# A change to a kernel

A Trainium2 kernel in raw Bass. Each change is traced through the code before it is run; then its result is given, and at the end why.

## The inputs

The reference program's inputs, by name, type and shape:

~~~text
L0_attn_a_x: float32 [32, 256, 128]
L0_attn_a_Wq: float32 [128, 128]
L0_attn_a_Wk: float32 [128, 128]
L0_attn_a_Wq2: float32 [128, 128]
L0_attn_a_Wk2: float32 [128, 128]
L0_attn_a_Wv: float32 [128, 128]
L0_attn_a_Wproj: float32 [128, 128]
L0_attn_b_W_charge: float32 [1, 128]
L0_attn_b_b_charge: float32 [1]
L0_attn_b_W_shell: float32 [64, 128]
L0_attn_b_b_shell: float32 [64]
L0_attn_b_omega: float32 [32, 64]
L0_attn_b_rff_bias: float32 [32]
L0_attn_b_W_combine: float32 [64, 320]
L0_attn_b_W_v: float32 [128, 128]
L0_attn_b_b_v: float32 [128]
L0_attn_b_W_out: float32 [128, 128]
L0_attn_b_b_out: float32 [128]
L0_attn_b_log_temp: float32 []
L0_ffn_centroids: float32 [8, 128]
L0_ffn_ln_g: float32 [128]
L0_ffn_ln_b: float32 [128]
L0_ffn_w1: float32 [8, 128, 512]
L0_ffn_b1: float32 [8, 512]
L0_ffn_w2: float32 [8, 512, 128]
L0_ffn_b2: float32 [8, 128]
~~~

## The kernel

This version passes the check below. Parts that the changes do not touch are left out, as marked.

~~~python
import math
from contextlib import ExitStack
import concourse.bass as bass
from concourse import mybir
F32 = mybir.dt.float32
BF16 = mybir.dt.bfloat16
I32 = mybir.dt.int32
U32 = mybir.dt.uint32
U16 = mybir.dt.uint16
ALU = mybir.AluOpType
ACT = mybir.ActivationFunctionType
AX = mybir.AxisListType
P = 128
D = 128
B, T = 32, 256
TOKENS = B * T
TILES = TOKENS // P
PER = T // P
# ... lines 19 to 25 left out
SHELL, RFF, ORDER = 64, 32, 4
# ... lines 27 to 43 left out
        self.eng, self.sem, self.n = eng, sem, 0
# ... lines 45 to 50 left out
    def sem(name):
        used.append(nc.alloc_semaphore(name))
        return used[-1]
# ... lines 54 to 114 left out
            sp.wait_ge(ident_loaded, 16)
        @block.vector
        def _(dve):
            for q in range(loads):
                dve.wait_ge(loaded[q], 16)
                for n in range(q * TILES // loads, (q + 1) * TILES // loads):
                    dve.bn_stats(k["halves"][:, n, :], k["x"][:, n, :]).then_inc(measured, 1)
def statistics(nc, sem, k, tag, twice=False):
    with ExitStack() as ctx:
        def sb(name, shape, dt=F32):
            return ctx.enter_context(nc.sbuf_tensor(f"{name}_{tag}", shape, dt))
        halves = k["halves"]
        moment = sb("moment", [P, TILES])
        gap = sb("gap", [P, TILES])
        gap2 = sb("gap2", [P, TILES])
        var = sb("var", [P, TILES])
        std = sb("std", [P, TILES])
        msum = sb("msum", [P, TILES])
        eps = sb("eps", [P, 1])
        step = sem(f"stat_step_{tag}")
        var_done = sem(f"var_done_{tag}")
        std_done = sem(f"std_done_{tag}")
        with nc.Block() as block:
            @block.vector
            def _(dve):
                link = Chain(dve, step)
                link(dve.memset(eps[:], EPS))
                link(dve.tensor_tensor(moment[:], halves[:, :, 2], halves[:, :, 5], ALU.add))
                link(dve.tensor_tensor(gap[:], halves[:, :, 1], halves[:, :, 4], ALU.subtract))
                link(dve.tensor_tensor(msum[:], halves[:, :, 1], halves[:, :, 4], ALU.add))
                link(dve.tensor_tensor(gap2[:], gap[:], gap[:], ALU.mult))
                dve.scalar_tensor_tensor(var[:], gap2[:], D / 4.0, moment[:], ALU.mult, ALU.add).then_inc(var_done, 1)
                dve.wait_ge(std_done, 1)
                link(dve.reciprocal(k["rstd"][:], std[:]))
                link(dve.scalar_tensor_tensor(k["shift"][:], msum[:], -0.5, k["rstd"][:], ALU.mult, ALU.mult))
                if twice:
                    link(dve.tensor_tensor(gap[:], var[:], k["rstd"][:], ALU.mult))
                    link(dve.tensor_tensor(var[:], gap[:], k["rstd"][:], ALU.mult))
                    dve.tensor_scalar(k["rstd_1"][:], k["rstd"][:], 1.0, None, ALU.add).then_inc(var_done, 1)
                    dve.wait_ge(std_done, 2)
                    link(dve.reciprocal(gap2[:], std[:]))
                    link(dve.tensor_tensor(k["rstd_2"][:], k["rstd"][:], gap2[:], ALU.mult))
                    link(dve.tensor_tensor(k["shift_2"][:], k["shift"][:], gap2[:], ALU.mult))
            @block.scalar
            def _(act):
                act.wait_ge(step, 1)
                for n in range(2 if twice else 1):
                    act.wait_ge(var_done, n + 1)
                    if n:
                        act.wait_ge(step, 9)
                    act.activation(std[:], var[:], ACT.Sqrt, bias=eps[:], scale=1.0 / D).then_inc(std_done, 1)
def attention_a(nc, sem, d, k):
    QUADS = H // 4
    HALVES = QUADS // 2
    KINDS = 2
    STEPS = 3 * HALVES
    GROUPS = [(0, 1, 0), (1, 1, 0), (0, 1, 1), (1, 1, 1), (0, 0, 0), (0, 0, 1)]
    LAG = 3
    DIAGONAL = [n for n, (keys, queries, half) in enumerate(GROUPS) if keys == queries]
    MASKS = len(DIAGONAL)
    ROOMS = 3
    with ExitStack() as ctx:
        def sb(name, shape, dt=F32):
            return ctx.enter_context(nc.sbuf_tensor(f"{name}_aa", shape, dt))
        def ps(name, shape):
            return ctx.enter_context(nc.psum_tensor(f"{name}_aa", shape, F32))
        w_qk = sb("w_qk", [P, 2, QUADS, KINDS, 32])
        w_v = sb("w_v", [P, D])
        w_proj = sb("w_proj", [P, D])
        rope = sb("rope", [P, PER, 2, DH])
        causal = sb("causal", [P, P])
        own = sb("own", [P, 4])
        xn = sb("xn", [P, PER, D])
        xn_t = sb("xn_t", [P, T])
        straight = sb("straight", [P, PER, 4 * H, DH])
        crossed = sb("crossed", [P, PER, 4 * H, DH])
        roped = sb("roped", [P, PER, 2, HALVES, P])
        q_t = [sb(f"q_t{i}", [P, HALVES, 4, T]) for i in range(2)]
        k_t = [sb(f"k_t{i}", [P, HALVES, T]) for i in range(2)]
        v = [sb(f"v{i}", [P, PER, QUADS * (4 * 32 + DH)]) for i in range(2)]
        first = [sb(f"first{i}", [P, 2, 4 * P]) for i in range(2)]
        patt = [sb(f"patt{i}", [P, 2, 4, P]) for i in range(LAG)]
        z_t = sb("z_t", [P, T])
        p_first = [ps(f"p_first{i}", [P, 512]) for i in range(2)]
        p_second = [ps(f"p_second{i}", [P, 512]) for i in range(ROOMS)]
        p_turn = ps("p_turn", [P, 512])
        p_misc = ps("p_misc", [P, 512])
        p_z = ps("p_z", [P, 512])
        weights = sem("aa_weights_loaded")
        cleared = sem("aa_values_cleared")
        own_done = sem("aa_own_rows_done")
        xn_done = sem("aa_xn_done")
        xt_done = sem("aa_xt_done")
        xt_copied = sem("aa_xt_copied")
        v_done = sem("aa_v_done")
        v_copied = sem("aa_v_copied")
        proj_done = sem("aa_projections_done")
# ... lines 212 to 218 stand in the diff
        first_copied = sem("aa_first_scores_copied")
        patt_done = sem("aa_pattern_done")
        masked = sem("aa_masked")
        z_done = sem("aa_z_done")
        z_copied = sem("aa_z_copied")
        y_done = sem("aa_y_done")
        x_added = sem("aa_x_added")
        measured = sem("aa_x_measured")
        def plan(eng, turn):
            turn(0, 0, 3)
            with eng.Fori(0, (B - 4) // 2) as i:
                for par in range(2):
                    turn(2 * i + 1 + par, 1 - par, 3)
            turn(B - 3, 1, 2)
            turn(B - 2, 0, 1)
            turn(B - 1, 1, 0)
        def at(n, count=1):
            return slice(n, n + count) if isinstance(n, int) else bass.ds(n, count)
        def later(g):
            return not isinstance(g, int) or g > 0
        with nc.Block() as block:
            @block.sync
            def _(sp):
                for s in range(4):
                    side, kind = s // 2, s % 2
                    sp.dma_start(w_qk[:, side, :, kind, :], d["w_qk"][:, s, :].rearrange("p (q e) -> p q e", q=QUADS)).then_inc(weights, 16)
                sp.dma_start(w_v[:], d["w_v_t"]).then_inc(weights, 16)
                sp.dma_start(w_proj[:], d["w_proj_t"]).then_inc(weights, 16)
                sp.dma_start(rope[:], d["c_rope"]).then_inc(weights, 16)
                sp.dma_start(causal[:], d["c_causal"]).then_inc(weights, 16)
            @block.gpsimd
            def _(pool):
                for t in v:
                    pool.memset(t[:], 0.0).then_inc(cleared, 1)
                pool.wait_ge(weights, 128)
                def add(g, t):
                    pool.wait_ge(terms_done, 3 * (PER * g + t + 1))
                    if later(g):
                        pool.wait_ge(turned, 2 * g)
                    pool.tensor_tensor(roped[:, t, :, :, :].rearrange("p s h e -> p (s h e)"), straight[:, t, :, :].rearrange("p s e -> p (s e)"),
                                       crossed[:, t, :, :].rearrange("p s e -> p (s e)"), ALU.add).then_inc(roped_done, 1)
                def mask(g, n):
                    for b in range(2):
                        pool.wait_ge(patt_done, 2 * (STEPS * g + n) + b + 1)
                        pool.tensor_tensor(patt[n % LAG][:, b, :, :], patt[n % LAG][:, b, :, :], causal[:, None, :].broadcast_to([P, 4, P]),
                                           ALU.mult).then_inc(masked, 1)
                add(0, 0)
                add(0, 1)
                add(1, 0)
                def turn(g, par, more):
                    if more:
                        add(g + 1, 1)
                    for n in DIAGONAL:
                        mask(g, n)
                    if more >= 2:
                        add(g + 2, 0)
                plan(pool, turn)
            @block.scalar
            def _(act):
                def normalise(g):
                    if later(g):
                        act.wait_ge(xt_done, g)
                    for t in range(PER):
                        n = PER * g + t
                        act.activation(xn[:, t, :], k["x"][:, at(n), :].rearrange("p a e -> p (a e)"), ACT.Identity,
                                       bias=k["shift"][:, at(n)], scale=k["rstd"][:, at(n)]).then_inc(xn_done, 1)
                def copy_xt(g):
                    act.wait_ge(xt_done, g + 1)
                    if later(g):
                        act.wait_ge(v_done, g)
                    act.activation(xn_t[:], p_misc[:, 0:T], ACT.Identity).then_inc(xt_copied, 1)
                def copy_v(g, par):
                    act.wait_ge(v_done, g + 1)
                    for t in range(PER):
                        spread = v[par][:, t, :].rearrange("p (q r) -> p q r", q=QUADS)[:, :, 0:4 * 32]
# ... lines 294 to 302 stand in the diff
                    act.wait_ge(turned, 2 * g + 2)
                    act.activation(k_t[par][:], p_turn[:, :].rearrange("p (h q) -> p h q", h=HALVES), ACT.Identity).then_inc(k_copied, 1)
                def copy_first(g, n):
                    for b in range(2):
                        unit = 2 * (STEPS * g + n) + b
                        act.wait_ge(first_done, unit + 1)
                        if later(g) or n >= 2:
                            act.wait_ge(patt_done, unit - 3)
                        act.activation(first[n % 2][:, b, :], p_first[b][:], ACT.Identity).then_inc(first_copied, 1)
                def copy_z(g):
                    act.wait_ge(z_done, STEPS * (g + 1))
                    if later(g):
                        act.wait_ge(y_done, g)
                    act.activation(z_t[:], p_z[:, 0:T], ACT.Identity).then_inc(z_copied, 1)
                act.wait_ge(own_done, 1)
                normalise(0)
                copy_xt(0)
# ... lines 320 to 326 stand in the diff
                def turn(g, par, more):
                    copy_first(g, 0)
# ... lines 329 to 343 stand in the diff
                    copy_first(g, 5)
                    if more >= 3:
                        normalise(g + 3)
                plan(act, turn)
                copy_z(B - 1)
            @block.vector
            def _(dve):
                dve.tensor_reduce(own[:], k["ident"][:].rearrange("p (r j e) -> p j r e", r=4, j=4), AX.XY, ALU.add).then_inc(own_done, 1)
                dve.wait_ge(weights, 128)
                def rotate(g, t):
                    dve.wait_ge(proj_done, PER * g + t + 1)
                    if later(g):
                        dve.wait_ge(roped_done, PER * (g - 1) + t + 1)
                    src = p_turn[:, :].rearrange("p (s e) -> p s e", e=DH)
                    dve.tensor_tensor(straight[:, t, :, :], src, rope[:, t, 0, None, :].broadcast_to([P, 4 * H, DH]),
                                      ALU.mult).then_inc(terms_done, 1)
                    for a in range(2):
                        here, there = slice(a * DH // 2, (a + 1) * DH // 2), slice((1 - a) * DH // 2, (2 - a) * DH // 2)
                        dve.tensor_tensor(crossed[:, t, :, there], src[:, :, here], rope[:, t, 1, None, here].broadcast_to([P, 4 * H, DH // 2]),
                                          ALU.mult).then_inc(terms_done, 1)
                def product(g, n):
                    for b in range(2):
                        unit = 2 * (STEPS * g + n) + b
                        dve.wait_ge(first_copied, unit + 1)
                        dve.wait_ge(second_done, unit + 1)
                        if b == 0 and (later(g) or n >= LAG):
# ... lines 370 to 375 stand in the diff
                    dve.scalar_tensor_tensor(xs, p_misc[:, 0:T].rearrange("p (t e) -> p t e", t=PER), 1.0 / (DH * DH),
                                             xs, ALU.mult, ALU.add).then_inc(x_added, 1)
                    dve.wait_ge(x_added, g + 1)
                    for t in range(PER):
                        dve.bn_stats(k["halves"][:, at(PER * g + t), :].rearrange("p a s -> p (a s)"),
# ... lines 381 to 386 stand in the diff
                    if more:
                        rotate(g + 1, 1)
                    product(g, 1)
                    product(g, 2)
# ... lines 391 to 396 stand in the diff
                        rotate(g + 2, 0)
                plan(dve, turn)
                add_x(B - 1)
            @block.tensor
            def _(pe):
                pe.wait_ge(weights, 128)
                def turn_xn(g):
# ... lines 404 to 409 stand in the diff
                def projection(g, t):
                    pe.wait_ge(xt_copied, g + 1)
                    if t:
                        pe.wait_ge(terms_done, 3 * (PER * g + 1))
                    elif later(g):
                        pe.wait_ge(k_copied, g)
                    for c in range(4):
                        mm = pe.matmul(p_turn[32 * c:32 * c + 32, :], xn_t[:, t * P + 32 * c:t * P + 32 * c + 32],
                                       w_qk[:].rearrange("p s q n e -> p (s q n e)"), start=True, stop=True)
# ... lines 419 to 426 stand in the diff
                                           xn_t[:, t * P + 32 * c:t * P + 32 * c + 32], w_v[:], start=True, stop=True)
                    mm.then_inc(v_done, 1)
# ... lines 429 to 435 stand in the diff
                            mm = pe.transpose(p_turn[:, at_col:at_col + P], roped[:, t, side, half, :], k["ident"][:])
                    mm.then_inc(turned, 1)
                def scores(g, par, n):
# ... lines 439 to 445 stand in the diff
                    for kind in range(KINDS):
                        for b in range(2):
                            rows = slice(32 * (2 * b + kind), 32 * (2 * b + kind) + 32)
                            if kind and (later(g) or unit + b > 2):
                                pe.wait_ge(patt_done, unit + b - 2)
                            out = p_second[(2 * n + b) % ROOMS] if kind else p_first[b]
                            pe.matmul(out[:], k_t[par][rows, half, keys * P:(keys + 1) * P],
                                      q_t[par][rows, half, :, queries * P:(queries + 1) * P],
                                      start=True, stop=True).then_inc(second_done if kind else first_done, 1)
                def z(g, par, n):
                    keys, queries, half = GROUPS[n]
                    if keys == queries:
                        pe.wait_ge(masked, 2 * (MASKS * g + DIAGONAL.index(n) + 1))
                    else:
                        pe.wait_ge(patt_done, 2 * (STEPS * g + n + 1))
                    if n == 0:
                        pe.wait_ge(v_copied, PER * g + PER)
                        if later(g):
                            pe.wait_ge(z_copied, g)
                    for b in range(2):
                        for c in range(4):
                            h = 4 * (2 * half + b) + c
                            begins = n in (0, 4) and b == 0
                            ends = n in (3, 5) and b == 1
                            mm = pe.matmul(p_z[32 * c:32 * c + 32, queries * P:(queries + 1) * P], v[par][:, keys, 32 * h:32 * h + 32],
                                           patt[n % LAG][:, b, c, :], start=begins, stop=ends)
# ... lines 472 to 478 stand in the diff
                                           w_proj[:], start=True, stop=True)
                    mm.then_inc(y_done, 1)
                turn_xn(0)
                projection(0, 0)
                projection(0, 1)
                values(0)
                turn_side(0, 0)
                turn_xn(1)
                turn_side(0, 1)
                projection(1, 0)
                def turn(g, par, more):
                    scores(g, par, 0)
                    if later(g):
                        z(g - 1, 1 - par, 4)
                    if more:
                        projection(g + 1, 1)
# ... lines 495 to 516 stand in the diff
                        projection(g + 2, 0)
                plan(pe, turn)
                z(B - 1, 1, 4)
                z(B - 1, 1, 5)
                output(B - 1)
def normalise_for_experts(nc, sem, d, k, norm_rows, layer):
    tag = f"n{layer}"
    steps = TILES // GROUP
    NB = 4
    with ExitStack() as ctx:
        def sb(name, shape, dt=F32):
            return ctx.enter_context(nc.sbuf_tensor(f"{name}_{tag}", shape, dt))
        def ps(name):
            return ctx.enter_context(nc.psum_tensor(f"{name}_{tag}", [P, 512], F32))
        k = {**k, "rstd_2": sb("rstd_2", [P, TILES]), "shift_2": sb("shift_2", [P, TILES])}
        statistics(nc, sem, k, tag, twice=True)
        norm = [sb(f"norm{i}", [P, GROUP, D]) for i in range(NB)]
        norm_t = [sb(f"norm_t{i}", [P, GROUP, P]) for i in range(2)]
        scores = sb("scores", [P, E, TILES])
        flip = sb("flip", [P, E, TILES], I32)
        key = sb("key", [P, E, TILES], I32)
        p_t = [ps(f"p_t{i}") for i in range(2)]
        p_sc = ps("p_sc")
        norm_done = sem(f"norm_done_{tag}")
        stored = [sem(f"norm_stored{i}_{tag}") for i in range(NB)]
        turned = sem(f"turned_{tag}")
        copied = sem(f"turned_copied_{tag}")
        scored = sem(f"scored_{tag}")
        kept = sem(f"scores_kept_{tag}")
        rows = norm_rows.rearrange("(n p) d -> p n d", p=P)
        def plan(eng, turn):
            with eng.Fori(0, steps // NB - 1) as i:
                for b in range(NB):
                    turn(NB * i + b, b, i)
            for b in range(NB):
                turn(steps - NB + b, b, steps // NB - 1)
        def at(n, count=1):
            return slice(n, n + count) if isinstance(n, int) else bass.ds(n, count)
        with nc.Block() as block:
            @block.sync
            def _(sp):
                for counter in (copied, scored):
                    sp.sem_inc(counter, 2)
                for counter in stored:
                    sp.sem_inc(counter, ROOM)
                sp.sem_inc(turned, NB)
                def turn(g, b, i):
                    sp.wait_ge(norm_done, GROUP * g + GROUP)
                    sp.dma_start(rows[:, at(GROUP * g, GROUP), :], norm[b][:]).then_inc(stored[b], 16)
                plan(sp, turn)
                for counter in stored:
                    sp.wait_ge(counter, ROOM + 16 * (steps // NB))
            @block.vector
            def _(dve):
                def turn(g, b, i):
                    dve.wait_ge(stored[b], ROOM + 16 * i)
                    dve.wait_ge(turned, g + 1)
                    for j in range(GROUP):
                        n = GROUP * g + j
                        dve.tensor_scalar(norm[b][:, j, :], k["x"][:, at(n), :].rearrange("p a e -> p (a e)"), k["rstd_2"][:, at(n)],
                                          k["shift_2"][:, at(n)], ALU.mult, ALU.add).then_inc(norm_done, 1)
                plan(dve, turn)
                dve.wait_ge(scored, steps + 2)
                dve.tensor_scalar(scores[:, :, :], p_sc[:, :].rearrange("p (n e) -> p e n", e=E), 0.0, None, ALU.add).then_inc(kept, 1)
                dve.wait_ge(kept, 1)
                dve.tensor_scalar(flip[:], scores[:].bitcast(I32), 31, -2**31, ALU.arith_shift_right, ALU.bitwise_or).then_inc(kept, 1)
                dve.wait_ge(kept, 2)
                dve.tensor_tensor(key[:], scores[:].bitcast(I32), flip[:], ALU.bitwise_xor).then_inc(kept, 1)
                dve.wait_ge(kept, 3)
                dve.tensor_scalar(flip[:], key[:], 16, 0xffff, ALU.arith_shift_right, ALU.bitwise_and).then_inc(kept, 1)
                dve.tensor_scalar(scores[:].bitcast(I32), key[:], 0xffff, None, ALU.bitwise_and).then_inc(kept, 1)
                dve.wait_ge(kept, 5)
                dve.tensor_copy(k["high_key"][:], flip[:]).then_inc(kept, 1)
                dve.tensor_copy(k["low_key"][:], scores[:].bitcast(I32)).then_inc(kept, 1)
            @block.tensor
            def _(pe):
                pe.wait_ge(k["norm_consts"], 16 * 3)
                def turn_rows(g, b):
# ... lines 595 to 598 left out
                    mm.then_inc(turned, 1)
                turn_rows(0, 0)
                def turn(g, b, i):
                    if not isinstance(g, int) or g < steps - 1:
# ... lines 603 to 610 left out
            def _(act):
                act.wait_ge(k["norm_consts"], 16 * 3)
                def turn(g, b, i):
                    act.wait_ge(turned, g + NB + 1)
                    act.wait_ge(scored, g + 1)
                    act.activation(norm_t[b % 2][:], p_t[b % 2][:, :].rearrange("p (j q) -> p j q", j=GROUP),
                                   ACT.Identity, bias=k["bias"][:, 0:1], scale=k["gain"][:, 0:1]).then_inc(copied, 1)
                plan(act, turn)
def experts(nc, sem, d, k, norm_rows, ffn_rows, layer):
# ... lines 620 to 625 left out
    with ExitStack() as ctx:
        def sb(name, shape, dt=F32):
            return ctx.enter_context(nc.sbuf_tensor(f"{name}_{tag}", shape, dt))
        def ps(name):
            return ctx.enter_context(nc.psum_tensor(f"{name}_{tag}", [P, 512], F32))
        digits, weight, before = k["digits"], k["weight"], k["before"]
# ... lines 632 to 729 left out
        def does(e):
            if not isinstance(e, int):
# ... lines 732 to 734 left out
        def list_of(l, par):
            return index[2] if isinstance(l, int) and l == E - 1 else index[par]
# ... lines 737 to 741 left out
        with nc.Block() as block:
            @block.sync
            def _(sp):
                def turn(e, par, half):
                    if isinstance(e, int) and e >= E:
                        return
                    at = bass.ds(e, 1) if not isinstance(e, int) else slice(e, e + 1)
# ... lines 749 to 752 left out
                    if not isinstance(e, int) or e > 1:
# ... lines 754 to 760 left out
            def _(dve):
# ... lines 762 to 776 left out
                def listing(l, par):
# ... lines 778 to 782 left out
                    def slots():
                        dve.wait_ge(chosen_ranked, l + 1)
                        link(dve.tensor_tensor_scan(upto[:], ones_f[:], p_list[:, TILES:2 * TILES], 0.0, ALU.mult, ALU.add))
                        link(dve.tensor_tensor(order[:], upto[:], p_list[:, 0:TILES], ALU.add))
                        link(dve.scalar_tensor_tensor(slot[:], order[:], 1.0, chosen[par][:], ALU.add, ALU.mult))
# ... lines 788 to 799 left out
                    def tiles():
                        if not isinstance(l, int) or l > 0:
                            dve.wait_ge(listed, l)
                        for kind in range(2):
                            dve.tensor_tensor(tile_of[:, kind, :, :], tile_is[:], place[:, kind * SLOTS, None, :].broadcast_to([P, HIGH, TILES]),
                                              ALU.mult).then_inc(tiles_done, 1)
                    def lane_chunk(c):
                        if c == 0 and (not isinstance(l, int) or l > 0):
# ... lines 808 to 814 left out
                    def result():
                        dve.wait_ge(listed, l + 1)
                        if not isinstance(l, int) or 1 < l < E - 1:
                            dve.wait_ge(scatters_seen, l - 1)
                        dve.tensor_scalar(tok_hi[:], p_idx[:, 0:SLOTS], float(P), None, ALU.mult).then_inc(index_done, 1)
# ... lines 820 to 823 left out
                def turn(e, par, half):
# ... lines 825 to 833 left out
                    if isinstance(e, int) and e >= E:
                        return
                    at = bass.ds(e, 1) if not isinstance(e, int) else slice(e, e + 1)
# ... lines 837 to 851 left out
                    link(dve.tensor_tensor(high_of[:], k["high_key"][:, at, :].rearrange("p a n -> p (a n)"), avail[:], ALU.mult))
                    for n in range(PASSES):
# ... lines 854 to 862 left out
                        if n == HALF:
# ... lines 864 to 866 left out
                            link(dve.tensor_scalar(wanted[:], ahead[:], -1.0, float(CAP), ALU.mult, ALU.add))
# ... lines 868 to 873 left out
                        link(dve.scalar_tensor_tensor(passed[:], count[:], wanted[:, 0:1] if low else float(CAP),
                                                      weight[:, HALF + j:HALF + j + 1].broadcast_to([P, CANDS]), ALU.is_ge, ALU.mult,
# ... lines 876 to 882 left out
                        if n == HALF - 1:
                            dve.tensor_scalar(higher[:], high_of[:], high_limit[:, 0:1], None, ALU.is_gt).then_inc(topped, 1)
                            link(dve.scalar_tensor_tensor(low_of[:], high_of[:], high_limit[:, 0:1], low_key, ALU.is_equal, ALU.mult))
                    dve.scalar_tensor_tensor(equal[:], low_key, low_limit[:, 0:1], level[:], ALU.is_equal, ALU.mult).then_inc(marked, 1)
# ... lines 887 to 890 left out
                    link(dve.tensor_scalar(need[:], sure[:], -1.0, float(CAP), ALU.mult, ALU.add))
                    link(dve.tensor_tensor_scan(total[:], ones_f[:], p_rank[:, TILES:2 * TILES], 0.0, ALU.mult, ALU.add))
                    link(dve.tensor_tensor(rank[:], total[:], p_rank[:, 0:TILES], ALU.add))
                    link(dve.scalar_tensor_tensor(within[:], rank[:], need[:, 0:1], equal[:], ALU.is_lt, ALU.mult))
# ... lines 895 to 900 left out
            def _(pe):
                pe.wait_ge(consts, 16 * 6)
                pe.wait_ge(sv, SETUP)
                def turn(e, par, half):
                    seek, lists, compute = does(e)
                    c = e - 2
                    rest = compute and (not isinstance(e, int) or c > 0)
                    def turn_rows(h):
# ... lines 909 to 911 left out
                        if not isinstance(e, int) or c > 0 or h > 0:
# ... lines 913 to 923 left out
                    def down(t, c=c, par=par):
                        pe.wait_ge(gelu_done, 8 * c + (4 if t < 4 else 8))
                        if t % 4 == 0 and (not isinstance(c, int) or c > 0):
# ... lines 927 to 950 left out
                    def rank_chosen(l, lpar):
                        pe.wait_ge(chosen_done, l + 1)
                        if not isinstance(l, int) or l > 0:
# ... lines 954 to 965 left out
                    if isinstance(e, int) and e == E + 1:
# ... lines 967 to 1011 left out
            def _(act):
                act.wait_ge(k["norm_consts"], 16 * 3)
                for n in range(TILES):
                    act.activation(k["x"][:, n, :], k["x"][:, n, :], ACT.Identity, bias=k["shift"][:, n:n + 1],
                                   scale=k["rstd_1"][:, n:n + 1]).then_inc(x_done, 1)
                def turn(e, par, half):
# ... lines 1018 to 1021 left out
                    later = not isinstance(e, int) or c > 0
                    def copy_rows(h):
                        act.wait_ge(rt_done, 2 * c + h + 1)
                        if later:
                            act.wait_ge(up_done, 8 * c)
                        act.activation(rows_t[:, h * 512:(h + 1) * 512], p_t[:], ACT.Identity, bias=k["bias"][:, 0:1],
                                       scale=k["gain"][:, 0:1]).then_inc(rt_copied, 1)
                    def gelu(m):
                        f, h = m % FC, m // FC
                        act.wait_ge(up_done, 8 * c + m + 1)
                        if later:
# ... lines 1033 to 1036 left out
                    def copy_y(h, c, par):
                        act.wait_ge(down_done, 2 * c + h + 1)
                        if isinstance(c, int) and c == E - 1:
                            act.wait_ge(scattered[par], 16 * SLOTS * (half - 1))
                        act.activation(yb[par][:, 4 * h:4 * h + 4, :], p_y[h][:, :].rearrange("p (t n) -> p t n", n=D),
                                       ACT.Identity).then_inc(y_copied, 1)
                    if later:
# ... lines 1044 to 1049 left out
                    if isinstance(e, int) and e == E + 1:
# ... lines 1051 to 1053 left out
            def _(pool):
                pool.wait_ge(consts, 16 * 6)
                def gather(l, lpar, seen):
                    if not isinstance(l, int) or l > 1:
                        pool.wait_ge(rt_done, 2 * l - 2)
                    if not isinstance(l, int) or 1 < l < E - 1:
# ... lines 1060 to 1071 left out
                def turn(e, par, half):
                    _, lists, compute = does(e)
                    if compute and (not isinstance(e, int) or e > 2):
# ... lines 1075 to 1081 left out
                    if isinstance(e, int) and e == E + 1:
# ... lines 1083 to 1122 left out
def attention_b(nc, sem, d, k):
    with ExitStack() as outer:
        def keep(name, shape, dt=F32):
            return outer.enter_context(nc.sbuf_tensor(f"{name}_ab", shape, dt))
        values = keep("values", [P, TILES, D])
        phases = keep("phases", [P, TILES, 2, RFF])
        powers = keep("powers", [P, TILES, NM])
        decay = keep("decay", [P, T])
        features(nc, d, k, sem, values, phases, powers, decay)
        attend(nc, d, k, sem, values, phases, powers, decay)
def features(nc, d, k, sem, values, phases, powers, decay):
    W = FEAT + D
    steps = TILES // GROUP
    with ExitStack() as ctx:
        def sb(name, shape, dt=F32):
            return ctx.enter_context(nc.sbuf_tensor(f"{name}_fe", shape, dt))
# ... lines 1139 to 1169 left out
        turned = [sem(f"fe_turned{i}") for i in range(2)]
# ... lines 1171 to 1182 left out
        def at(n, count=1):
            return slice(n, n + count) if isinstance(n, int) else bass.ds(n, count)
        with nc.Block() as block:
            @block.sync
            def _(sp):
                for counter in (*copied, *turned, *made, ss_done):
# ... lines 1189 to 1202 left out
            def _(pe):
# ... lines 1204 to 1207 left out
                def turn_rows(g, par, i):
# ... lines 1209 to 1212 left out
                    mm.then_inc(turned[par], 1)
                turn_rows(0, 0, 0)
                def turn(g, par, i, more):
                    if more:
# ... lines 1217 to 1225 left out
            def _(act):
# ... lines 1227 to 1229 left out
                link(act.activation(small[1][:], small[0][:], ACT.Exp, scale=-1.0))
                link(act.activation(small[2][:], small[1][:], ACT.Ln, bias=1.0))
                link(act.activation(small[3][:], temp[:], ACT.Relu))
                def normalise(g, par, i):
                    act.wait_ge(turned[par], ROOM + i)
                    for j in range(GROUP):
                        n = GROUP * g + j
                        act.activation(a[par][:, j, :], k["x"][:, at(n), :].rearrange("p a e -> p (a e)"), ACT.Identity,
                                       bias=k["shift"][:, at(n)], scale=k["rstd"][:, at(n)]).then_inc(a_done, 1)
                normalise(0, 0, 0)
                def turn(g, par, i, more):
                    if more:
                        normalise(g + 1, 1 - par, i + par)
                    act.wait_ge(turned[par], ROOM + i + 1)
                    act.wait_ge(made[par], ROOM + i)
                    act.activation(a_t[par][:], p_t[par][:, :].rearrange("p (j q) -> p j q", j=GROUP),
                                   ACT.Identity).then_inc(copied[par], 1)
# ... lines 1247 to 1253 left out
                link(act.activation(phases[:, :, 0, :], size[:], ACT.Sin, bias=quarter[:], scale=-1.0))
                link(act.activation(phases[:, :, 1, :], arg[:], ACT.Sin))
            @block.vector
            def _(dve):
# ... lines 1258 to 1266 left out
                link(dve.tensor_scalar(decay[:], decay[:], small[5][:, 0:1], None, ALU.mult))
                def turn(g, par, i, more):
                    dve.wait_ge(made[par], ROOM + i + 1)
                    for half in range(2):
# ... lines 1271 to 1274 left out
                        dve.tensor_tensor(values[:, part, :], src[:, :, FEAT:W],
# ... lines 1276 to 1279 left out
                    dve.tensor_tensor(sq[:], shell, shell, ALU.mult).then_inc(squared, 1)
# ... lines 1281 to 1286 left out
                link(dve.tensor_tensor(proj[:], feat[:, :, SHELL + 1:FEAT], ss[:, :, None].broadcast_to([P, TILES, RFF]), ALU.mult))
# ... lines 1288 to 1290 left out
                for m in range(1, NM):
                    link(dve.tensor_tensor(powers[:, :, m], powers[:, :, m - 1], charge[:], ALU.mult))
                link(dve.tensor_tensor(powers[:], powers[:], c_mag[:, None, :].broadcast_to([P, TILES, NM]), ALU.mult))
                link(dve.tensor_scalar(turns[:], proj[:], 1.0 / (2 * math.pi), ROUND, ALU.mult, ALU.add))
                link(dve.tensor_scalar(turns[:], turns[:], ROUND, None, ALU.subtract))
                for part in TWO_PI:
                    link(dve.scalar_tensor_tensor(proj[:], turns[:], -part, proj[:], ALU.mult, ALU.add))
                dve.tensor_scalar(arg[:], proj[:], -PI, PI, ALU.max, ALU.min).then_inc(arg_done, 1)
def attend(nc, d, k, sem, values, phases, powers, decay):
    KC = 3
    with ExitStack() as ctx:
        def sb(name, shape, dt=F32):
            return ctx.enter_context(nc.sbuf_tensor(f"{name}_at", shape, dt))
# ... lines 1304 to 1311 left out
        tp_t = [sb(f"tp_t{i}", [P, KC, T]) for i in range(2)]
        phi_t = [sb(f"phi_t{i}", [P, T]) for i in range(2)]
# ... lines 1314 to 1317 left out
        o_t = [sb(f"o_t{i}", [P, T]) for i in range(2)]
# ... lines 1319 to 1350 left out
        def plan(eng, turn):
            turn(0, 0)
            with eng.Fori(0, (B - 4) // 2) as i:
                turn(2 * i + 1, 1)
                turn(2 * i + 2, 0)
            for g in range(B - 3, B):
                turn(g, g % 2)
        def there(g):
            return not isinstance(g, int) or 0 <= g < B
        def at(n, count=1):
            return slice(n, n + count) if isinstance(n, int) else bass.ds(n, count)
        with nc.Block() as block:
# ... lines 1363 to 1375 left out
            def _(pool):
# ... lines 1377 to 1380 left out
                def products(g, par):
                    pool.wait_ge(tpt_done, PER * (g + 1))
                    for t in range(PER):
                        tile = at(PER * g + t)
                        pool.tensor_tensor(tp[par][:, t, 0:NM * 2 * RFF].rearrange("p (m f) -> p m f", m=NM),
                                           phases[:, tile, :, :].rearrange("p a b c -> p a (b c)").broadcast_to([P, NM, 2 * RFF]),
                                           powers[:, tile, :].rearrange("p a m -> p m a").broadcast_to([P, NM, 2 * RFF]),
                                           ALU.mult).then_inc(tp_done, 1)
                def values_and_bias(g, par):
                    pool.wait_ge(o_done, g + 1)
                    pool.tensor_copy(v[par][:], values[:, at(PER * g, PER), :]).then_inc(v_done, 1)
# ... lines 1392 to 1403 left out
            def _(pe):
# ... lines 1405 to 1412 left out
                def combine(g, par):
                    pe.wait_ge(tpt_copied, ROOM + PER * g + PER)
                    pe.wait_ge(phi_copied, ROOM + g)
                    for c in range(KC):
                        mm = pe.matmul(p_phi[:, 0:T], w_comb[:, c, :], tp_t[par][:, c, :], start=(c == 0), stop=(c == KC - 1))
                    mm.then_inc(phi_done, 1)
                def scores(g, par):
# ... lines 1420 to 1423 left out
                    pe.matmul(p_s[par][:, P:2 * P], phi_t[par][:, P:T], phi_t[par][:, 0:P], start=True, stop=True)
                    pe.matmul(p_s[par][:, 2 * P:3 * P], phi_t[par][:, P:T], phi_t[par][:, P:T], start=True, stop=False)
# ... lines 1426 to 1432 left out
                def mix(g, par):
# ... lines 1434 to 1436 left out
                    pe.matmul(p_o[:, 0:T], v[par][:, 0, :], prob_t[par][:, 0:T], start=True, stop=False)
                    pe.matmul(p_o[:, P:T], v[par][:, 1, :], prob_t[par][:, T:384], start=False, stop=True).then_inc(o_done, 1)
# ... lines 1439 to 1460 left out
                output(B - 1, 1)
            @block.scalar
            def _(act):
                def copy_products(g, par):
                    for t in range(PER):
                        act.wait_ge(tpt_done, PER * (g + 2) + t + 1)
                        act.activation(tp_t[par][:, :, t * P:(t + 1) * P], p_tp[t][:, 0:KC * P].rearrange("p (c q) -> p c q", c=KC),
                                       ACT.Identity).then_inc(tpt_copied, 1)
                def copy_phi(g, par):
                    act.wait_ge(phi_done, g + 1)
                    act.wait_ge(s_done, 2 * PER - 2 + g + 1)
                    act.activation(phi_t[par][:], p_phi[:, 0:T], ACT.Identity).then_inc(phi_copied, 1)
# ... lines 1473 to 1480 left out
                def copy_o(g, par):
                    act.wait_ge(o_done, g + 3)
                    act.wait_ge(y_done, 2 * PER - 2 + g + 1)
                    act.activation(o_t[par][:], p_o[:, 0:T], ACT.Identity).then_inc(o_copied, 1)
# ... lines 1485 to 1496 left out
            def _(dve):
                def logits(g, par):
                    wait_apart(dve, s_done, 2 * PER + g + 1, passed)
                    dve.tensor_tensor_reduce(logit[par][:, 0:P], p_s[par][:, 0:P], decay[:, P:T], 1.0, -3.0e38,
                                             ALU.mult, ALU.max, top[par][:, 0:1]).then_inc(l_done, 1)
                    dve.tensor_tensor_reduce(logit[par][:, P:384], p_s[par][:, P:384], decay[:], 1.0, -3.0e38,
                                             ALU.mult, ALU.max, top[par][:, 1:2]).then_inc(l_done, 1)
                    dve.wait_ge(l_done, 2 * PER + 2 * g + 2)
                    dve.tensor_scalar(ntop[par][:], top[par][:], -1.0, None, ALU.mult).then_inc(n_done, 1)
# ... lines 1506 to 1508 left out
                def add(g, par):
# ... lines 1510 to 1514 left out
                    for t in range(PER):
                        xs = k["x"][:, at(PER * g + t), :].rearrange("p a e -> p (a e)")
                        dve.scalar_tensor_tensor(xs, p_y[:, t * D:(t + 1) * D], rmass[par][:, t:t + 1], xs,
                                                 ALU.mult, ALU.add).then_inc(x_done, 1)
# ... lines 1519 to 1530 left out
                add(B - 1, 1)
def _layouts(i):
    import numpy as np
    out = {}
    ws = [np.asarray(i[n]).T for n in ("L0_attn_a_Wq", "L0_attn_a_Wq2", "L0_attn_a_Wk", "L0_attn_a_Wk2")]
    out["w_qk"] = np.stack(ws, 1)
    out["w_v_t"] = np.asarray(i["L0_attn_a_Wv"]).T
    proj_t = np.asarray(i["L0_attn_a_Wproj"]).T.reshape(H // 4, 4, DH, D)
    out["w_proj_t"] = proj_t.transpose(1, 0, 2, 3).reshape(P, D)
    out["centroids_t"] = np.asarray(i["L0_ffn_centroids"]).T
    out["w_shell_t"] = np.asarray(i["L0_attn_b_W_shell"]).T
    out["w_charge_t"] = np.asarray(i["L0_attn_b_W_charge"]).T
    out["w_vb_t"] = np.asarray(i["L0_attn_b_W_v"]).T
    out["w_out_t"] = np.asarray(i["L0_attn_b_W_out"]).T
    out["omega_t"] = np.asarray(i["L0_attn_b_omega"]).T
    out["b_shell_wide"] = np.repeat(np.asarray(i["L0_attn_b_b_shell"])[:, None], P, 1)
    comb = np.zeros((3 * P, P), np.float32)
    comb[:NM * 2 * RFF, :64] = np.asarray(i["L0_attn_b_W_combine"]).T
    out["w_comb_pad"] = comb.reshape(3, P, P).transpose(1, 0, 2)
    return {n: np.ascontiguousarray(a) for n, a in out.items()}
def _constants():
# ... lines 1552 to 1555 left out
    freqs = np.outer(np.arange(T, dtype=np.float32), inv.astype(np.float32)).astype(np.float32)
# ... lines 1557 to 1574 left out
    q, m = np.arange(P)[:, None], np.arange(T)[None, :]
# ... lines 1576 to 1578 left out
    scale = math.sqrt(2.0 / (2 * RFF)) * math.sqrt(math.exp(-0.5))
    mags = [math.sqrt(1.0 / math.factorial(m) + 1e-10) * scale for m in range(NM)]
# ... lines 1581 to 1585 left out
def kernel(**inputs):
# ... lines 1587 to 1596 left out
    handles["out"] = nc.dram_tensor("out", (B, T, D), F32, kind="ExternalOutput").ap()
# ... lines 1598 to 1600 left out
~~~

## The check

Each version is built for the chip and then run in the instruction-level simulator with its race detector on. The run must end, and the outputs must be finite and agree with the reference within bounds. A version can fail by a data race, a semaphore race, a deadlock, NaN or inf, wrong values, a read of memory that it has not written, or a refusal by the build. The simulator fills memory that was never written with NaN and refuses most reads of bytes that still belong to an earlier tile.

## Change 1, to the kernel above

~~~diff
--- before.py
+++ after.py
@@ -212,7 +212,8 @@
         terms_done = sem("aa_rotation_terms_done")
         roped_done = sem("aa_roped_done")
         turned = sem("aa_turned")
-        q_spread = sem("aa_queries_spread")
+        q_spread = sem("aa_even_queries_spread")
+        q_spread_too = sem("aa_odd_queries_spread")
         k_copied = sem("aa_keys_copied")
         first_done = sem("aa_first_scores_done")
         second_done = sem("aa_second_scores_done")
@@ -294,9 +295,9 @@
                         act.activation(spread.rearrange("p q (c w) -> p q c w", c=4)[:, :, :, 0:DH],
                                        p_misc[:, T + t * P:T + (t + 1) * P].rearrange("p (q c e) -> p q c e", q=QUADS, e=DH),
                                        ACT.Identity).then_inc(v_copied, 1)
-                def spread_queries(g, par, pads):
+                def spread_queries(g, par):
                     act.wait_ge(turned, 2 * g + 1)
-                    for j in pads:
+                    for j in range(2):
                         act.activation(q_t[par][:, :, j, :], p_turn[:, :].rearrange("p (h q) -> p h q", h=HALVES), ACT.Identity,
                                        scale=own[:, j:j + 1]).then_inc(q_spread, 1)
                 def copy_keys(g, par):
@@ -320,7 +321,7 @@
                 normalise(1)
                 act.wait_ge(cleared, 2)
                 copy_v(0, 0)
-                spread_queries(0, 0, range(4))
+                spread_queries(0, 0)
                 copy_xt(1)
                 copy_keys(0, 0)
                 normalise(2)
@@ -329,15 +330,14 @@
                     copy_first(g, 1)
                     if later(g):
                         copy_z(g - 1)
+                    if more:
+                        copy_v(g + 1, 1 - par)
                     copy_first(g, 2)
-                    if more:
-                        spread_queries(g + 1, 1 - par, (0, 1))
                     copy_first(g, 3)
                     if more:
-                        spread_queries(g + 1, 1 - par, (2, 3))
+                        spread_queries(g + 1, 1 - par)
                     copy_first(g, 4)
                     if more:
-                        copy_v(g + 1, 1 - par)
                         copy_keys(g + 1, 1 - par)
                     if more >= 2:
                         copy_xt(g + 2)
@@ -370,6 +370,11 @@
                             dve.wait_ge(z_done, STEPS * g + n - LAG + 1)
                         dve.tensor_tensor(patt[n % LAG][:, b, :, :].rearrange("p h q -> p (h q)"), p_second[(2 * n + b) % ROOMS][:],
                                           first[n % 2][:, b, :], ALU.mult).then_inc(patt_done, 1)
+                def spread_queries(g, par):
+                    dve.wait_ge(turned, 2 * g + 1)
+                    for j in range(2, 4):
+                        dve.tensor_scalar(q_t[par][:, :, j, :], p_turn[:, :].rearrange("p (h q) -> p h q", h=HALVES), own[:, j:j + 1], None,
+                                          ALU.mult).then_inc(q_spread_too, 1)
                 def add_x(g):
                     dve.wait_ge(y_done, g + 1)
                     xs = k["x"][:, at(PER * g, PER), :]
@@ -381,6 +386,8 @@
                                      k["x"][:, at(PER * g + t), :].rearrange("p a e -> p (a e)")).then_inc(measured, 1)
                 rotate(0, 0)
                 rotate(0, 1)
+                dve.wait_ge(own_done, 1)
+                spread_queries(0, 0)
                 rotate(1, 0)
                 def turn(g, par, more):
                     product(g, 0)
@@ -391,6 +398,8 @@
                     if later(g):
                         add_x(g - 1)
                     product(g, 3)
+                    if more:
+                        spread_queries(g + 1, 1 - par)
                     product(g, 4)
                     product(g, 5)
                     if more >= 2:
@@ -404,6 +413,8 @@
                     pe.wait_ge(xn_done, PER * g + PER)
                     if later(g):
                         pe.wait_ge(v_copied, PER * g)
+                    if not isinstance(g, int) or g > 2:
+                        pe.wait_ge(x_added, g - 2)
                     for t in range(PER):
                         mm = pe.transpose(p_misc[:, t * P:(t + 1) * P], xn[:, t, :], k["ident"][:])
                     mm.then_inc(xt_done, 1)
@@ -419,8 +430,6 @@
                     mm.then_inc(proj_done, 1)
                 def values(g):
                     pe.wait_ge(xt_copied, g + 1)
-                    if not isinstance(g, int) or g > 1:
-                        pe.wait_ge(x_added, g - 1)
                     for t in range(PER):
                         for c in range(4):
                             mm = pe.matmul(p_misc[32 * c:32 * c + 32, T + t * P:T + (t + 1) * P],
@@ -429,7 +438,8 @@
                 def turn_side(g, side):
                     pe.wait_ge(roped_done, PER * g + PER)
                     if side:
-                        pe.wait_ge(q_spread, 4 * g + 4)
+                        pe.wait_ge(q_spread, 2 * g + 2)
+                        pe.wait_ge(q_spread_too, 2 * g + 2)
                     for half in range(HALVES):
                         for t in range(PER):
                             at_col = (half * PER + t) * P
@@ -439,7 +449,8 @@
                     keys, queries, half = GROUPS[n]
                     unit = 2 * (STEPS * g + n)
                     if n == 0:
-                        pe.wait_ge(q_spread, 4 * g + 4)
+                        pe.wait_ge(q_spread, 2 * g + 2)
+                        pe.wait_ge(q_spread_too, 2 * g + 2)
                         pe.wait_ge(k_copied, g + 1)
                     if later(g) or n > 0:
                         pe.wait_ge(first_copied, unit)
@@ -472,7 +483,7 @@
                     mm.then_inc(z_done, 1)
                 def output(g):
                     pe.wait_ge(z_copied, g + 1)
-                    pe.wait_ge(xt_copied, min(g + 3, B) if isinstance(g, int) else g + 3)
+                    pe.wait_ge(v_copied, PER * min(g + 3, B) if isinstance(g, int) else PER * g + 3 * PER)
                     for t in range(PER):
                         for c in range(4):
                             mm = pe.matmul(p_misc[32 * c:32 * c + 32, t * P:(t + 1) * P], z_t[:, t * P + 32 * c:t * P + 32 * c + 32],
@@ -495,22 +506,22 @@
                     scores(g, par, 1)
                     if later(g):
                         z(g - 1, 1 - par, 5)
+                    if more:
+                        values(g + 1)
                     scores(g, par, 2)
                     if later(g):
                         output(g - 1)
                     z(g, par, 0)
-                    if more:
-                        turn_side(g + 1, 0)
                     scores(g, par, 3)
                     z(g, par, 1)
                     if more:
-                        values(g + 1)
+                        turn_side(g + 1, 0)
                     scores(g, par, 4)
                     z(g, par, 2)
+                    if more >= 2:
+                        turn_xn(g + 2)
                     if more:
                         turn_side(g + 1, 1)
-                    if more >= 2:
-                        turn_xn(g + 2)
                     scores(g, par, 5)
                     z(g, par, 3)
                     if more >= 2:
~~~

### Trace

**Step 1. The hunks in order.**
- Semaphores: `q_spread` is renamed, and `q_spread_too` is added.
- ACT `spread_queries` writes only j = 0, 1 of `q_t[par]`. It reads `p_turn` and `own` and increments `q_spread`.
- ACT prologue: the call loses its argument.
- ACT turn: `copy_v(g+1)` moves before `copy_first(g, 2)`. One spread call stands after `copy_first(g, 3)`.
- DVE gains `spread_queries` for j = 2, 3. It reads `p_turn` and `own`, writes `q_t[par]`, and increments `q_spread_too`.
- DVE prologue: a wait on `own_done` and a spread stand before `rotate(1, 0)`.
- DVE turn: a spread stands after `product(g, 3)`.
- PE `turn_xn` gains `x_added >= g - 2` for g > 2, and `values` loses its `x_added` wait.
- PE `turn_side(…, 1)` and `scores` wait on both spread semaphores.
- PE `output` waits on `v_copied` instead of `xt_copied`.
- PE turn: `values`, `turn_side(…, 0)` and `turn_xn` move.

**Step 2. Is the new DVE operand legal?** `p_turn` viewed as `p (h q)` has 512 columns, giving [P, 2, 256] since T = 256. `q_t[par][:, :, j, :]` is [P, HALVES, T], the same shape. There is one PSUM tensor input, fp32 output to SBUF, and a [P, 1] scalar. VectorE may read that. `own` is written by DVE itself and read after `dve.wait_ge(own_done, 1)`; program order alone does not make such a scalar visible. All four j planes are written: 0 and 1 by ACT, 2 and 3 by DVE.

**Step 3. Spread counts.** Each engine adds 2 per g. For g = 0 the waits ask for 2 and 2, for g = 1 they ask for 4 and 4, and for g = 31 they ask for 64 and 64. Each semaphore has a single incrementing engine, so no foreign increment can meet a wait.

**Step 4. `p_misc`, now serialised differently.** Turn g on PE issues `values(g+1)`, `output(g-1)`, then `turn_xn(g+2)`.
- `values(g+1)` waits `xt_copied >= g+2`, so the ACT read of the transposes is over. `turn_xn(g+1)` had waited `x_added >= g-1`, so `add_x(g-2)` is over too.
- `output(g-1)` waits `v_copied >= 2g+4`, which `copy_v(g+1)` completes.
- `turn_xn(g+2)` waits `x_added >= g`, which `add_x(g-1)` supplies.

For g = 0, `turn_xn(2)` has no output before it and waits `v_copied >= 4`. For g = 1, `output(0)` waits 6 and `turn_xn(3)` waits `x_added >= 1`. Each transition of the bank is closed in these trips.

**Step 5. The tail of `p_misc`.** `output(30)` in turn 31 waits `v_copied >= 64`, already true, and no `turn_xn` intervenes after `add_x(29)`. Can it overwrite what `add_x(29)` reads? `output(30)` also waits `z_copied >= 31`. That needs `z(30, 5)`, hence masks after `product(30, 5)`. DVE issued that product only after `dve.wait_ge(x_added, g + 1)` inside `add_x(29)`, so the read had ended. `output(31)` is ordered the same way through `product(31, 5)`.

**Step 6. The earlier `copy_v`.** It writes `v[1-par]`, which `z(g-1, …)` reads. `copy_z(g-1)` just before it waits `z_done >= 6g`. PE also issues `values(g+1)` after `z(g-1, 5)`, and matmuls complete in order. For g = 0 the buffer is fresh after `cleared >= 2`. That reuse is covered.

**Step 7. `xn_t` and `xn`.** `copy_xt(g+2)` waits `xt_done >= g+3`. Those transposes follow `projection(g+1, 1)` and `values(g+1)` on PE, so both reads have completed. `normalise(g+3)` waits `xt_done >= g+3`, which protects `xn`.

**Step 8. Do the new orders deadlock?** In the prologue, PE issues `turn_side(0, 0)` (turned 1) and `turn_xn(1)`. `turn_side(0, 1)` then needs 2 and 2. ACT reaches its spread after `copy_v(0, 0)`, and DVE reaches its own after two rotates. `copy_xt(1)` follows ACT's spread and its transposes need only `v_copied >= 2`.

In turn g, `copy_v` needs `values(g+1)`, which PE issues before `scores(g, 2)`. `output(g-1)` needs `copy_z` and `copy_v`, both ahead of `copy_first(g, 2)`. `add_x(g-1)` needs that output, ahead of `scores(g, 3)`. `product(g, 3)` needs `z(g, 0)` and `scores(g, 3)`. Both spreads need `turn_side(g+1, 0)`, whose additions need `rotate(g+1, 1)`, already issued before `product(g, 1)`. `scores(g, 4)` needs `patt_done` up to 12g+7, one half of `product(g, 3)`, which precedes DVE's spread. `copy_xt(g+2)` needs `turn_xn(g+2)`, issued before `turn_side(g+1, 1)`. No cycle appears.

**Step 9. `p_turn` against PE writes.** `turn_side(g+1, 1)` overwrites the bank after both spread counts. `projection(g+2, 0)` waits `k_copied >= g+2`. `turn_side(g+1, 0)` waits `roped_done`, which lies behind the rotation terms. `q_t[1-par]` was last read by `scores(g-1, 5)`, before the `turned` increment on PE.

**Step 10. `p_turn` between its two readers.** Is ACT's read ordered with DVE's? Both open with the same wait, `turned >= 2 * g + 1`. ACT then runs two activations over `p_turn[:, :]`, and DVE runs two `tensor_scalar` over `p_turn[:, :]`. `p_turn` is [P, 512] fp32, exactly one 2 KiB bank, and all four quadrants are touched by both. Neither engine waits for `q_spread` or `q_spread_too`; only PE does.

In the prologue, ACT can stand at `turned >= 1` after `copy_v(0, 0)` and DVE after `rotate(0, 1)`, so one increment releases both. In turn g, DVE's spread follows `product(g, 3)`, which waits for `copy_first(g, 3)`. That orders it after the ACT copy, not after the ACT spread.

The Trainium skill's PSUM page says that two different engines on one bank and quadrant at once raise `PSUM_COLLISION`, and names ScalarE read with VectorE read. It adds that the colliding readers mostly get wrong data. Both accesses being reads therefore does not close this. Before the change all four planes were read by ACT alone.

**Step 11. Weighing.** The `p_misc` moves, `v` reuse, counts and queue orders hold. The remaining fault is the unordered pair of bank accesses on `p_turn`, first met at `spread_queries(0, 0)` and repeated every turn. The uncertainty is whether the race detector counts two reads of one PSUM bank. If it tracks only conflicts involving a write, nothing else found would fail. The forecast is a PSUM bank conflict reported as a data race.

Verdict before the run: it fails with a data race (chance of passing: 37 in 100).

### Result

The version failed with a data race.

~~~text
PsumBankConflict: PSUM bank conflict (core 0): Activation READ(p_turn_aa) and the earlier DVE READ(p_turn_aa) both use PSUM bank 5, partitions 0-31, and nothing orders them: the earlier instruction is DVE instruction #81 and engine Activation is only synchronized with DVE instructions through #79.
Prior Instruction I-1028 : DVE TensorScalarPtr out=[dt.float32@q_t0_aa_set+768:[[2048, 128], [1024, 2], [1, 256]]] in=[dt.float32@p_turn_aa_set:[[512, 128], [1, 512]], dt.float32@own_aa_set+3:[[4, 128], [1, 1]]] op0=AluOpType.mult reverse0=False op1=AluOpType.bypass reverse1=False apply_transpose=False is_tensor_scalar_addr=False is_scalar_tensor_tensor=False is_tensor_tensor_scan=False negate_second_output=False  update:S[aa_odd_queries_spread]++1
Current Instruction I-481 : ACT Activation wait:S[aa_turned]>=1 out=[dt.float32@q_t0_aa_set:[[2048, 128], [1024, 2], [1, 256]]] in=[dt.float32@p_turn_aa_set:[[512, 128], [1, 512]], 0, dt.float32@own_aa_set:[[4, 128], [1, 1]], 0] func=ActivationFunctionType.Identity  update:S[aa_even_queries_spread]++1
~~~

## Trying a fix

Step 10 found this: both `spread_queries(0, 0)` calls open on `aa_turned`. DVE #81 is its j = 3 read of `p_turn_aa`, bank 5; Activation's j = 0 read knows DVE only through #79. DVE must wait for ACT's two counts in `q_spread`, in prologue and turns alike.

~~~diff
--- before.py
+++ after.py
@@ -373,4 +373,5 @@
                 def spread_queries(g, par):
                     dve.wait_ge(turned, 2 * g + 1)
+                    dve.wait_ge(q_spread, 2 * g + 2)
                     for j in range(2, 4):
                         dve.tensor_scalar(q_t[par][:, :, j, :], p_turn[:, :].rearrange("p (h q) -> p h q", h=HALVES), own[:, j:j + 1], None,
~~~

ACT adds two to `q_spread` per g, so the wait puts both DVE reads after both ACT reads in every trip. `copy_keys` stays behind `q_spread_too` through `turn_side`. ACT's spread needs `turn_side(g + 1, 0)`, which needs nothing from DVE after `product(g, 3)`, so no cycle appears. Only ACT increments the semaphore. The moved `p_misc` work recounts cleanly; a hidden second fault is the main remaining risk. Chance of passing: 88 in 100.

The patched version passed the check.

The pass confirms that one wait on `q_spread` orders the two engines' reads in the prologue and in the loop; it was not run on a chip. The patch cures the fault and keeps the split. It gives up the overlap of the two spreads, which the bank forbids. "DVE must wait" is false: ACT waiting for `q_spread_too` would order the pair too, though the pass does not prove that variant. The check reports nothing in any other place.

## Why change 1 failed

The deciding rule is on the Trainium skill's PSUM page: two engines on one bank and quadrant need ordering, reads against reads included. Before the change ACT alone read the queries from `p_turn`, and PE waited for `q_spread` at `4 * g + 4` before it overwrote them. A chip would be harmed whenever the reads overlap: `PSUM_COLLISION`, with mostly wrong data for colliding readers. Whether they overlap here was not run.

The trace in hindsight. The forecast was right, and step 10 decided it. Step 8 is false where the transposes for `copy_xt(1)` "need only `v_copied >= 2`": `turn_xn(1)` also waits `xn_done >= 4`, which ACT's earlier `normalise(1)` supplies, so no deadlock follows. Step 11 is false in "repeated every turn": both calls stand under `if more`, and turn 31 has more = 0, so the pair recurs in turns 0 to 30 only. The result settles step 11's doubt: the checker does object to two reads of one PSUM bank. The patched version passed with the `p_misc` moves and the earlier `copy_v` in place, so the check finds no second fault behind the first.

To carry over. When work on one PSUM tile is split between ScalarE and VectorE, check that a semaphore orders the two engines' accesses to that bank and quadrant, even if both only read; a shared wait on the producer does not order them.
